# A change to a kernel

A Trainium2 kernel in Tile. Each change is traced through the code before it is run; then its result is given, and at the end why.

## The kernel

This version passes the check below.

~~~python
import math
from contextlib import ExitStack
import concourse.bass as bass
import concourse.tile as tile
from concourse import mybir
from concourse.masks import make_identity
from concourse._compat import with_exitstack
F32 = mybir.dt.float32
I32 = mybir.dt.int32
F32R = mybir.dt.float32r
AF = mybir.ActivationFunctionType
ALU = mybir.AluOpType
AX = mybir.AxisListType
P = 128
H = 16
HD = 8
G = 4
SL = H // G
W = 32
NEG = -1e30
LN_EPS = 1e-5
RMS_EPS = 1e-6
TOPK_EPS = 1e-9
LOOPS = 2
TOP_K = 2
@with_exitstack
def kernel_body(
    ctx: ExitStack,
    tc: tile.TileContext,
    x: bass.AP,
    a0_wq: bass.AP,
    a0_wk: bass.AP,
    a0_wv: bass.AP,
    f0_gate: bass.AP,
    f0_up: bass.AP,
    f0_down: bass.AP,
    a1_wq: bass.AP,
    a1_wk: bass.AP,
    a1_wv: bass.AP,
    a1_gq: bass.AP,
    a1_bq: bass.AP,
    a1_gk: bass.AP,
    a1_bk: bass.AP,
    a1_wo: bass.AP,
    a1_bo: bass.AP,
    f1_norm: bass.AP,
    f1_router: bass.AP,
    f1_w1: bass.AP,
    f1_w3: bass.AP,
    f1_w2: bass.AP,
    out: bass.AP,
):
    nc = tc.nc
    B, S, D = x.shape
    NT = S // P
    HID = f0_gate.shape[0]
    NHC = HID // P
    E, _, F = f1_w1.shape
    NFC = F // P
    assert D == P and S == 512 and NT == 4 and NFC == 2
    const = ctx.enter_context(tc.tile_pool(name="const", bufs=1))
    wpool = ctx.enter_context(tc.tile_pool(name="wpool", bufs=1))
    pads = ctx.enter_context(tc.tile_pool(name="pads", bufs=1))
    xs = ctx.enter_context(tc.tile_pool(name="xs", bufs=2))
    work = ctx.enter_context(tc.tile_pool(name="work", bufs=2))
    small = ctx.enter_context(tc.tile_pool(name="small", bufs=2))
    ps_w = ctx.enter_context(tc.tile_pool(name="ps_w", bufs=3, space=bass.MemoryType.PSUM))
    ps_a = ctx.enter_context(tc.tile_pool(name="ps_a", bufs=2, space=bass.MemoryType.PSUM))
    def wide(name):
        return ps_w.tile([P, 2, 512], F32, tag="wide", name=name)
    def acc_tile(name):
        return ps_a.tile([P, 512], F32, tag="acc", name=name)
    ident = const.tile([P, P], F32, name="ident")
    make_identity(nc, ident)
    mhalf = const.tile([P, NT], F32, name="mhalf")
    nc.gpsimd.memset(mhalf, -0.5)
    ones_r = const.tile([P, P], F32R, name="ones_r")
    nc.gpsimd.memset(ones_r.bitcast(F32), 1.0)
    maskw = const.tile([P, S], F32, name="maskw")
    nc.gpsimd.memset(maskw, 0.0)
    nc.gpsimd.affine_select(
        out=maskw[:, S - P : S], in_=maskw[:, S - P : S], pattern=[[-1, P]],
        compare_op=ALU.is_ge, fill=NEG, base=0, channel_multiplier=1,
    )
    before = const.tile([P, E, E], F32, name="before")
    nc.gpsimd.memset(before, 1.0)
    nc.gpsimd.affine_select(
        out=before, in_=before, pattern=[[1, E], [-1, E]],
        compare_op=ALU.is_gt, fill=0.0, base=0, channel_multiplier=0,
    )
    def load_x(b):
        xt = xs.tile([P, NT, D], F32, tag="x0", name=f"x0_{b}")
        nc.sync.dma_start(xt, x[b].rearrange("(t p) d -> p t d", p=P))
        return xt
    next_x = load_x(0)
    def row(src, n, name):
        t = const.tile([P, n], F32, name=name)
        nc.scalar.dma_start(t, src.unsqueeze(0).to_broadcast([P, n]))
        return t
    def transposed(dst, blocks):
        for i in range(0, len(blocks), 4):
            part = blocks[i : i + 4]
            pt = wide("pt_w")
            for j, blk in enumerate(part):
                nc.tensor.transpose(pt[:, 0, j * P : (j + 1) * P], blk, ident)
            nc.vector.tensor_copy(dst[:, i * P : (i + len(part)) * P], pt[:, 0, : len(part) * P])
    def attn_weights(ws, name):
        raw = work.tile([P, len(ws), D], F32, tag="e", name=f"raw_{name}", bufs=4)
        for i, w in enumerate(ws):
            (nc.sync, nc.scalar)[i % 2].dma_start(raw[:, i, :], w)
        t = wpool.tile([P, len(ws) * D], F32, name=f"wT_{name}")
        transposed(t, [raw[:, i, :] for i in range(len(ws))])
        return t
    w0T = attn_weights([a0_wq, a0_wk, a0_wv], "a0")
    def int_weights(w, nblk, name):
        raw = work.tile([P, nblk, P], I32, tag="qkn", name=f"rawi_{name}", bufs=1)
        nc.sync.dma_start(raw, w)
        fl = work.tile([P, nblk, P], F32, tag="sq", name=f"rawf_{name}", bufs=1)
        nc.vector.tensor_copy(fl, raw)
        nc.vector.tensor_scalar(fl, fl, 1.0 / 127.0, None, ALU.mult)
        t = wpool.tile([P, nblk * P], F32, name=f"wT_{name}")
        transposed(t, [fl[:, i, :] for i in range(nblk)])
        return t
    wgT = int_weights(f0_gate.rearrange("(c p) d -> p c d", p=P), NHC, "gate")
    wuT = int_weights(f0_up.rearrange("(c p) d -> p c d", p=P), NHC, "up")
    wdT = int_weights(f0_down.rearrange("d (c h) -> d c h", h=P), NHC, "down")
    w1T = attn_weights([a1_wq, a1_wk, a1_wv, a1_wo], "a1")
    w1_heads = w1T[:, : 2 * D].rearrange("p (h d) -> p h d", d=HD)
    w1_mean = small.tile([P, 2 * H], F32, tag="wmean", name="w1_mean", bufs=1)
    nc.vector.tensor_reduce(w1_mean, w1_heads, AX.X, ALU.add)
    nc.vector.scalar_tensor_tensor(
        w1_heads, w1_mean.unsqueeze(2).to_broadcast([P, 2 * H, HD]), -1.0 / HD, w1_heads, ALU.mult, ALU.add
    )
    bo_r = row(a1_bo, D, "bo_r")
    norm_r = row(f1_norm, D, "norm_r")
    gains = const.tile([P, 2, H, HD], F32, name="gains")
    shifts = const.tile([P, 2, H, HD], F32, name="shifts")
    for i, (g, b) in enumerate(((a1_gq, a1_bq), (a1_gk, a1_bk))):
        for dst, src in ((gains, g), (shifts, b)):
            r = row(src, HD, f"row_{src.name if hasattr(src, 'name') else ''}{i}_{dst is gains}")
            nc.vector.tensor_copy(dst[:, i], r.unsqueeze(1).to_broadcast([P, H, HD]))
    router_sb = wpool.tile([P, E], F32, name="router_sb")
    nc.scalar.dma_start(router_sb, f1_router)
    w1_sb = wpool.tile([P, E, F], F32, name="w1_sb")
    w3_sb = wpool.tile([P, E, F], F32, name="w3_sb")
    w2_sb = wpool.tile([P, E, NFC, D], F32, name="w2_sb")
    nc.sync.dma_start(w1_sb, f1_w1.rearrange("e d f -> d e f"))
    nc.scalar.dma_start(w3_sb, f1_w3.rearrange("e d f -> d e f"))
    nc.sync.dma_start(w2_sb.rearrange("p e c d -> p (e c) d"), f1_w2.rearrange("e (c p) d -> p (e c) d", p=P))
    mps = [pads.tile([P, NT * G, W], F32, name=f"mpad{k}") for k in range(2)]
    for t in mps:
        nc.gpsimd.memset(t, 0.0)
    qkv_pads = []
    for i in range(2):
        qk = pads.tile([P, 2, NT, H, W], F32, name=f"qk{i}")
        vp = pads.tile([P, NT, H, W], F32, name=f"vpad{i}")
        nc.gpsimd.memset(vp, 0.0)
        nc.gpsimd.memset(vp.rearrange("p t h w -> p (t h) w")[:, :, HD : HD + 1], 1.0)
        qkv_pads.append((qk, vp))
    def rsqrt(dst, src, n):
        nc.gpsimd.tensor_tensor(dst, src, mhalf[:, :n], ALU.pow)
    def layernorm(src, name, tag="xn", bufs=2):
        st = small.tile([P, NT, 6], F32, tag="st", name=f"st_{name}")
        mv = small.tile([P, NT, 2], F32, tag="mv", name=f"mv_{name}")
        for t in range(NT):
            nc.vector.bn_stats(st[:, t, :], src[:, t, :])
        for t in range(NT):
            nc.vector.bn_aggr(mv[:, t, :], st[:, t, :])
        rs = small.tile([P, NT], F32, tag="rs", name=f"rs_{name}")
        nc.gpsimd.tensor_scalar(rs, mv[:, :, 1], LN_EPS, None, ALU.add)
        rsqrt(rs, rs, NT)
        xn = work.tile([P, NT, D], F32, tag=tag, name=f"{tag}_{name}", bufs=bufs)
        for t in range(NT):
            nc.vector.tensor_scalar(
                xn[:, t, :], src[:, t, :], mv[:, t, 0:1], rs[:, t : t + 1], ALU.subtract, ALU.mult
            )
        return xn
    def feature_major(src, name, tag="xT"):
        pt = wide(f"pt_{name}")
        for t in range(NT):
            nc.tensor.transpose(pt[:, 0, t * P : (t + 1) * P], src[:, t, :], ident)
        xT = work.tile([P, S], F32, tag=tag, name=f"{tag}_{name}")
        nc.scalar.copy(xT, pt[:, 0, :])
        return xT
    def project(xT, wT, name):
        qk, v = wide(f"pj_{name}"), acc_tile(f"pv_{name}")
        for t in range(NT):
            for i, dst in enumerate((qk[:, 0], qk[:, 1], v)):
                nc.tensor.matmul(
                    dst[:, t * P : (t + 1) * P], xT[:, t * P : (t + 1) * P], wT[:, i * D : (i + 1) * D],
                    start=True, stop=True,
                )
        return qk, v
    def put_v(v, vp):
        nc.scalar.copy(
            vp.rearrange("p t h w -> p (t h) w")[:, :, :HD], v.rearrange("p (r d) -> p r d", d=HD)
        )
    def put_halves(src, qk):
        rows = qk.rearrange("p i t h (a w) -> p i (t h) a w", a=2)
        q = src[0].unsqueeze(2).to_broadcast([P, NT * H * HD, 2])
        nc.scalar.copy(rows[:, 0, :, 0, :].bitcast(F32R), q)
        nc.vector.tensor_tensor(rows[:, 0, :, 1, :].bitcast(F32R), q, rows[:, 0, :, 0, :], ALU.subtract)
        k = src[1].rearrange("p (r d) -> p r d", d=HD).unsqueeze(2).to_broadcast([P, NT * H, 2, HD])
        parts = qk[:, 1].rearrange("p t h (a d c) -> p (t h a) d c", a=2, c=2)
        nc.scalar.copy(parts[:, :, :, 0].bitcast(F32R), k)
        nc.vector.tensor_tensor(parts[:, :, :, 1].bitcast(F32R), k, parts[:, :, :, 0], ALU.subtract)
    def rsqrt_newton(y, x, n, name):
        t = small.tile([P, n], F32, tag="nwt", name=f"nwt_{name}")
        nc.vector.tensor_scalar(t.bitcast(I32), x.bitcast(I32), 1, None, ALU.logical_shift_right)
        nc.vector.tensor_scalar(y.bitcast(I32), t.bitcast(I32), -1.0, float(0x5F3759DF), ALU.mult, ALU.add)
        for _ in range(3):
            nc.vector.scalar_tensor_tensor(t, x, -0.5, y, ALU.mult, ALU.mult)
            nc.vector.tensor_tensor(t, t, y, ALU.mult)
            nc.vector.scalar_tensor_tensor(y, t, 1.5, y, ALU.add, ALU.mult)
    def put_qk_normed(pj, qk, name):
        n = 2 * NT * H
        src = pj.rearrange("p i (r d) -> p (i r) d", d=HD)
        sq = work.tile([P, n, HD], F32, tag="sq", name=f"sq_{name}", bufs=1)
        nc.scalar.activation(sq, src, AF.Square)
        var = small.tile([P, n], F32, tag="lnv", name=f"lnv_{name}")
        nc.vector.tensor_reduce(var, sq, AX.X, ALU.add)
        nc.vector.tensor_scalar(var, var, 1.0 / HD, LN_EPS, ALU.mult, ALU.add)
        rs = small.tile([P, n], F32, tag="lnr", name=f"lnr_{name}")
        rsqrt_newton(rs, var, n, name)
        rows = work.tile([P, n, HD], F32, tag="qkn", name=f"qkn_{name}", bufs=1)
        nc.vector.tensor_tensor(rows, src, rs.unsqueeze(2).to_broadcast([P, n, HD]), ALU.mult)
        by_token = rows.rearrange("p (i t h) d -> p i t (h d)", i=2, t=NT)
        for i in range(2):
            for vec, op in ((gains, ALU.mult), (shifts, ALU.add)):
                v = vec[:, i].rearrange("p h d -> p (h d)").unsqueeze(1).to_broadcast([P, NT, D])
                nc.gpsimd.tensor_tensor(by_token[:, i], by_token[:, i], v, op)
        flat = rows.rearrange("p (i r) d -> p i (r d)", i=2)
        put_halves((flat[:, 0], flat[:, 1]), qk)
    def attention(qk, vp, o, causal, scale, name):
        def first(s, state):
            pt = wide(f"pqk_{name}_{s}")
            for i in range(2):
                for t in range(NT):
                    src = qk[:, i, t, s * G : (s + 1) * G].rearrange("p g w -> p (g w)")
                    nc.tensor.transpose(pt[:, i, t * P : (t + 1) * P], src, ident)
            qkT = work.tile([P, 2, S], F32R, tag="qkT", name=f"qkT_{name}_{s}")
            nc.scalar.copy(qkT, pt)
            yield
            mx = small.tile([P, NT, G], F32, tag="mx", name=f"mx_{name}_{s}")
            for t in range(NT):
                n = (t + 1) * P if causal else S
                for gp in range(G // 2):
                    sc = wide(f"s1_{name}_{s}_{t}_{gp}")
                    for j in range(2):
                        r = (2 * gp + j) * W
                        nc.tensor.matmul(
                            sc[:, j, :n], qkT[r : r + W, 0, t * P : (t + 1) * P], qkT[r : r + W, 1, :n],
                            start=True, stop=True,
                        )
                    if not causal:
                        nc.vector.tensor_reduce(mx[:, t, 2 * gp : 2 * gp + 2], sc, AX.X, ALU.max)
                    else:
                        for j in range(2):
                            junk = work.tile([P, S], F32, tag="junk", name=f"junk_{name}_{s}_{t}_{gp}_{j}", bufs=1)
                            nc.vector.tensor_tensor_reduce(
                                out=junk[:, :n], in0=sc[:, j, :n], in1=maskw[:, S - n :],
                                scale=1.0, scalar=-3.0e38, op0=ALU.add, op1=ALU.max,
                                accum_out=mx[:, t, 2 * gp + j : 2 * gp + j + 1],
                            )
                    yield
            mp = mps[s % 2]
            mxf = mx.rearrange("p t g -> p (t g)")
            nc.vector.tensor_scalar(mp[:, :, 0].bitcast(F32R), mxf, -1.0, None, ALU.mult)
            nc.vector.scalar_tensor_tensor(
                mp[:, :, 1].bitcast(F32R), mxf, -1.0, mp[:, :, 0], ALU.mult, ALU.subtract
            )
            pm = wide(f"pm_{name}_{s}")
            for t in range(NT):
                nc.tensor.transpose(
                    pm[:, 0, t * P : (t + 1) * P],
                    mp[:, t * G : (t + 1) * G, :].rearrange("p g w -> p (g w)"), ident,
                )
            qmT = work.tile([P, S], F32R, tag="qmT", name=f"qmT_{name}_{s}")
            nc.scalar.copy(qmT, pm[:, 0, :])
            state[s] = (qkT, qmT)
            yield
        def second(s, state):
            qkT, qmT = state.pop(s)
            acc = acc_tile(f"acc_{name}_{s}")
            for c in range(NT):
                q0 = c * P if causal else 0
                es = [None, None]
                for gp in (1, 0):
                    sc = wide(f"s2_{name}_{s}_{c}_{gp}")
                    for j in range(2):
                        r = (2 * gp + j) * W
                        nc.tensor.matmul(
                            sc[:, j, q0:], qkT[r : r + W, 1, c * P : (c + 1) * P], qkT[r : r + W, 0, q0:],
                            start=True, stop=False,
                        )
                    for j in range(2):
                        r = (2 * gp + j) * W
                        nc.tensor.matmul(
                            sc[:, j, q0:], ones_r[r : r + 2, :], qmT[r : r + 2, q0:], start=False, stop=True
                        )
                    e = work.tile([P, 2, S], F32, tag="e", name=f"e_{name}_{s}_{c}_{gp}", bufs=4)
                    nc.scalar.activation(e[:, :, q0:], sc[:, :, q0:], AF.Exp, scale=scale)
                    if causal:
                        nc.gpsimd.affine_select(
                            out=e[:, :, q0 : q0 + P], in_=e[:, :, q0 : q0 + P], pattern=[[0, 2], [1, P]],
                            compare_op=ALU.is_ge, fill=0.0, base=0, channel_multiplier=-1,
                        )
                    es[gp] = e
                    yield
                for g in range(G):
                    nc.tensor.matmul(
                        acc[g * W : (g + 1) * W, q0:], vp[:, c, s * G + g, :], es[g // 2][:, g % 2, q0:],
                        start=(c == 0), stop=(c == NT - 1),
                    )
                yield
            oT = work.tile([P, S], F32, tag="oT", name=f"oT_{name}_{s}")
            nc.scalar.copy(oT, acc)
            po = wide(f"po_{name}_{s}")
            for t in range(NT):
                nc.tensor.transpose(po[:, 0, t * P : (t + 1) * P], oT[:, t * P : (t + 1) * P], ident)
            heads = po[:, 0, :].rearrange("p (t g w) -> p (t g) w", g=G, w=W)
            rden = small.tile([P, NT * G], F32, tag="rden", name=f"rden_{name}_{s}")
            nc.vector.reciprocal(rden, heads[:, :, HD])
            nc.vector.tensor_tensor(
                o[:, :, s * G * HD : (s + 1) * G * HD].rearrange("p t (g d) -> p t g d", d=HD),
                heads[:, :, :HD].rearrange("p (t g) d -> p t g d", g=G),
                rden.rearrange("p (t g) -> p t g", g=G).unsqueeze(3).to_broadcast([P, NT, G, HD]),
                ALU.mult,
            )
            yield
        state = {}
        for s in range(SL + 1):
            live = []
            if s < SL:
                live.append(first(s, state))
            if s > 0:
                live.append(second(s - 1, state))
            while live:
                for g in list(live):
                    try:
                        next(g)
                        yield
                    except StopIteration:
                        live.remove(g)
    def front(b, xt, result):
        qk, vp = qkv_pads[0]
        xn = layernorm(xt, f"a{b}")
        xT = feature_major(xn, f"a{b}")
        yield
        pj, pv = project(xT, w0T, f"a{b}")
        put_halves((pj[:, 0], pj[:, 1]), qk)
        put_v(pv, vp)
        yield
        o = work.tile([P, NT, D], F32, tag="o", name=f"o_a{b}")
        yield from attention(qk, vp, o, False, 1.0 / math.sqrt(D), f"a{b}")
        x1 = xs.tile([P, NT, D], F32, tag="x1", name=f"x1_{b}")
        nc.gpsimd.tensor_tensor(x1, xt, o, ALU.add)
        xn = layernorm(x1, f"f{b}")
        xT = feature_major(xn, f"f{b}")
        yield
        hT = work.tile([P, NHC, S], F32, tag="hT", name=f"hT_{b}", bufs=1)
        for c in range(NHC):
            gu = wide(f"gu_{b}_{c}")
            nc.tensor.matmul(gu[:, 0, :], wgT[:, c * P : (c + 1) * P], xT, start=True, stop=True)
            nc.tensor.matmul(gu[:, 1, :], wuT[:, c * P : (c + 1) * P], xT, start=True, stop=True)
            th = work.tile([P, S], F32, tag="th", name=f"th_{b}_{c}")
            nc.scalar.activation(th, gu[:, 0, :], AF.Tanh, scale=0.5)
            nc.vector.scalar_tensor_tensor(th, th, 1.0, gu[:, 0, :], ALU.add, ALU.mult)
            nc.vector.tensor_tensor(hT[:, c, :], th, gu[:, 1, :], ALU.mult)
            yield
        po = acc_tile(f"fo_{b}")
        for t in range(NT):
            for c in range(NHC):
                nc.tensor.matmul(
                    po[:, t * P : (t + 1) * P], hT[:, c, t * P : (t + 1) * P], wdT[:, c * P : (c + 1) * P],
                    start=(c == 0), stop=(c == NHC - 1),
                )
        x2 = xs.tile([P, NT, D], F32, tag="x2", name=f"x2_{b}")
        nc.vector.scalar_tensor_tensor(
            x2.rearrange("p t d -> p (t d)"), po, 0.5, x1.rearrange("p t d -> p (t d)"), ALU.mult, ALU.add
        )
        yield
        qk, vp = qkv_pads[1]
        xn = layernorm(x2, f"c{b}")
        xT = feature_major(xn, f"c{b}")
        yield
        pj, pv = project(xT, w1T, f"c{b}")
        put_v(pv, vp)
        put_qk_normed(pj, qk, f"c{b}")
        yield
        o = work.tile([P, NT, D], F32, tag="o", name=f"o_c{b}")
        yield from attention(qk, vp, o, True, 1.0, f"c{b}")
        x2b = work.tile([P, NT, D], F32, tag="x2b", name=f"x2b_{b}", bufs=1)
        nc.gpsimd.tensor_tensor(x2b, x2, bo_r.unsqueeze(1).to_broadcast([P, NT, D]), ALU.add)
        oT = feature_major(o, f"o{b}")
        po = acc_tile(f"ao_{b}")
        for t in range(NT):
            nc.tensor.matmul(
                po[:, t * P : (t + 1) * P], oT[:, t * P : (t + 1) * P], w1T[:, 3 * D : 4 * D], start=True, stop=True
            )
        x3 = xs.tile([P, NT, D], F32, tag="x3", name=f"x3_{b}")
        nc.vector.tensor_tensor(
            x3.rearrange("p t d -> p (t d)"), po, x2b.rearrange("p t d -> p (t d)"), ALU.add
        )
        result.append(x3)
        yield
    def route(zT, name):
        n = NT * E
        pl = wide(f"pl_{name}")
        for t in range(NT):
            nc.tensor.matmul(
                pl[:, 0, t * E : (t + 1) * E], zT[:, t * P : (t + 1) * P], router_sb, start=True, stop=True
            )
        logits = pl[:, 0, :n].rearrange("p (t e) -> p t e", e=E)
        stat = small.tile([P, NT], F32, tag="stat", name=f"stat_{name}")
        nc.vector.tensor_reduce(stat, logits, AX.X, ALU.max)
        sc = small.tile([P, NT, E], F32, tag="score", name=f"score_{name}")
        nc.vector.tensor_tensor(sc, logits, stat.unsqueeze(2).to_broadcast([P, NT, E]), ALU.subtract)
        nc.scalar.activation(sc, sc, AF.Exp)
        tot = small.tile([P, NT], F32, tag="tot", name=f"tot_{name}")
        nc.vector.tensor_reduce(tot, sc, AX.X, ALU.add)
        nc.vector.reciprocal(tot, tot)
        nc.vector.tensor_tensor(sc, sc, tot.unsqueeze(2).to_broadcast([P, NT, E]), ALU.mult)
        mine = sc.unsqueeze(3).to_broadcast([P, NT, E, E])
        other = sc.unsqueeze(2).to_broadcast([P, NT, E, E])
        gt = small.tile([P, NT, E, E], F32, tag="gt", name=f"gt_{name}")
        eq = small.tile([P, NT, E, E], F32, tag="eq", name=f"eq_{name}")
        nc.vector.tensor_tensor(gt, other, mine, ALU.is_gt)
        nc.vector.tensor_tensor(eq, other, mine, ALU.is_equal)
        eqf = eq.rearrange("p t e j -> p t (e j)")
        nc.vector.tensor_tensor(
            eqf, eqf, before.rearrange("p e j -> p (e j)").unsqueeze(1).to_broadcast([P, NT, E * E]), ALU.mult
        )
        nc.vector.tensor_tensor(gt, gt, eq, ALU.add)
        rank = small.tile([P, NT, E], F32, tag="rank", name=f"rank_{name}")
        nc.vector.tensor_reduce(rank, gt, AX.X, ALU.add)
        cw = small.tile([P, NT, E], F32, tag="cw", name=f"cw_{name}")
        nc.vector.scalar_tensor_tensor(cw, rank, TOP_K - 0.5, sc, ALU.is_lt, ALU.mult)
        top = small.tile([P, NT], F32, tag="top", name=f"top_{name}")
        nc.vector.tensor_reduce(top, cw, AX.X, ALU.add)
        nc.vector.tensor_scalar(top, top, TOPK_EPS, None, ALU.add)
        nc.vector.reciprocal(top, top)
        nc.vector.scalar_tensor_tensor(
            cw, cw, 0.5, top.unsqueeze(2).to_broadcast([P, NT, E]), ALU.mult, ALU.mult
        )
        return cw
    def experts(b, x3):
        z = layernorm(x3, f"m{b}", tag="z0", bufs=1)
        yield
        for loop in range(LOOPS):
            name = f"m{b}_{loop}"
            ss = small.tile([P, NT], F32, tag="ss", name=f"ss_{name}")
            sq = work.tile([P, D], F32, tag="zsq", name=f"zsq_{name}", bufs=1)
            for t in range(NT):
                nc.scalar.activation(sq, z[:, t, :], AF.Square, accum_out=ss[:, t : t + 1])
            nc.gpsimd.tensor_scalar(ss, ss, 1.0 / D, RMS_EPS, ALU.mult, ALU.add)
            rsqrt(ss, ss, NT)
            zn = work.tile([P, NT, D], F32, tag="zn", name=f"zn_{name}")
            for t in range(NT):
                nc.vector.scalar_tensor_tensor(
                    zn[:, t, :], z[:, t, :], ss[:, t : t + 1], norm_r, ALU.mult, ALU.mult
                )
            zT = feature_major(zn, name, tag="zT")
            yield
            cw = route(zT, name)
            yield
            znew = xs.tile([P, NT, D], F32, tag="z", name=f"z_{name}")
            def down(e, h):
                po = acc_tile(f"eo_{name}_{e}")
                for t in range(NT):
                    for c in range(NFC):
                        nc.tensor.matmul(
                            po[:, t * P : (t + 1) * P], h[:, c, t * P : (t + 1) * P], w2_sb[:, e, c, :],
                            start=(c == 0), stop=(c == NFC - 1),
                        )
                base = z if e == 0 else znew
                for t in range(NT):
                    nc.vector.scalar_tensor_tensor(
                        znew[:, t, :], po[:, t * P : (t + 1) * P], cw[:, t, e : e + 1], base[:, t, :],
                        ALU.mult, ALU.add,
                    )
            pending = None
            for e in range(E):
                pg = wide(f"pg_{name}_{e}")
                pu = wide(f"pu_{name}_{e}")
                for w_sb, pt in ((w1_sb, pg), (w3_sb, pu)):
                    for c in range(NFC):
                        nc.tensor.matmul(
                            pt[:, c, :], w_sb[:, e, c * P : (c + 1) * P], zT, start=True, stop=True
                        )
                h = work.tile([P, NFC, S], F32, tag="h", name=f"h_{name}_{e}", bufs=3)
                nc.scalar.activation(h, pg, AF.Tanh, scale=0.5)
                nc.vector.scalar_tensor_tensor(h, h, 1.0, pg, ALU.add, ALU.mult)
                nc.vector.tensor_tensor(h, h, pu, ALU.mult)
                if pending is not None:
                    down(*pending)
                pending = (e, h)
                yield
            down(*pending)
            z = znew
            yield
        res = work.tile([P, NT, D], F32, tag="zn", name=f"res_{b}")
        nc.gpsimd.tensor_tensor(res, x3, z, ALU.add)
        nc.sync.dma_start(out[b].rearrange("(t p) d -> p t d", p=P), res)
    def advance(steps):
        return next(steps, "ended") != "ended"
    FRONT_STEPS, EXPERT_STEPS = 200, LOOPS * (E + 3) + 1
    back = iter(())
    for b in range(B):
        xt = next_x
        if b + 1 < B:
            next_x = load_x(b + 1)
        result = []
        n = done = 0
        for _ in front(b, xt, result):
            n += 1
            while done * FRONT_STEPS < n * EXPERT_STEPS and advance(back):
                done += 1
        while advance(back):
            pass
        back = experts(b, result[0])
    while advance(back):
        pass
_INS = [
    "L0_attn_x", "L0_attn_Wq", "L0_attn_Wk", "L0_attn_Wv",
    "L0_ffn_w_gate", "L0_ffn_w_up", "L0_ffn_w_down",
    "L1_attn_Wq", "L1_attn_Wk", "L1_attn_Wv", "L1_attn_gq", "L1_attn_bq", "L1_attn_gk", "L1_attn_bk",
    "L1_attn_Wo", "L1_attn_bo",
    "L1_ffn_norm_w", "L1_ffn_router_w", "L1_ffn_w1", "L1_ffn_w3", "L1_ffn_w2",
]
def kernel(**inputs):
    import numpy as _np
    import concourse.bacc as _bacc
    import concourse.tile as _tile
    from concourse import mybir as _mybir
    from concourse.bass_utils import run_bass_kernel_spmd as _run
    nc = _bacc.Bacc("TRN2", target_bir_lowering=False, num_devices=1)
    arrays, args = {}, []
    for name in _INS:
        a = _np.ascontiguousarray(inputs[name])
        arrays[f"in_{name}_dram"] = a
        args.append(nc.dram_tensor(f"in_{name}_dram", a.shape, _mybir.dt.from_np(a.dtype), kind="ExternalInput").ap())
    shape = tuple(inputs["L0_attn_x"].shape)
    args.append(nc.dram_tensor("out_0_dram", shape, _mybir.dt.float32, kind="ExternalOutput").ap())
    with _tile.TileContext(nc) as tc:
        kernel_body(tc, *args)
    r = _run(nc, [arrays], core_ids=[0])
    return r.results[0]["out_0_dram"]
~~~

## The check

Each version is built for the chip and then run in the instruction-level simulator with its race detector on. The run must end, and the outputs must be finite and agree with the reference within bounds. A version can fail by a data race, a semaphore race, a deadlock, NaN or inf, wrong values, a read of memory that it has not written, or a refusal by the build. The simulator fills memory that was never written with NaN and refuses most reads of bytes that still belong to an earlier tile. Tile gives a tile its slot at its first write; tiles of one tag take their slots in the order in which the code first writes them, while other ready work may be reordered; a deadlock over slots is found when the kernel is built.

## Change 1, to the kernel above

~~~diff
--- before.py
+++ after.py
@@ -17,7 +17,7 @@
 G = 4
 SL = H // G
 W = 32
-NEG = -1e30
+NEG = -(2.0 ** 100)
 LN_EPS = 1e-5
 RMS_EPS = 1e-6
 TOPK_EPS = 1e-9
@@ -76,18 +76,19 @@
     nc.gpsimd.memset(mhalf, -0.5)
     ones_r = const.tile([P, P], F32R, name="ones_r")
     nc.gpsimd.memset(ones_r.bitcast(F32), 1.0)
-    maskw = const.tile([P, S], F32, name="maskw")
-    nc.gpsimd.memset(maskw, 0.0)
+    ident_r = const.tile([P, P], F32R, name="ident_r")
+    nc.vector.tensor_copy(ident_r, ident)
+    later_f = work.tile([P, P], F32, tag="xT", name="later_f")
+    nc.gpsimd.memset(later_f, 0.0)
     nc.gpsimd.affine_select(
-        out=maskw[:, S - P : S], in_=maskw[:, S - P : S], pattern=[[-1, P]],
+        out=later_f, in_=later_f, pattern=[[-1, P]],
         compare_op=ALU.is_ge, fill=NEG, base=0, channel_multiplier=1,
     )
-    before = const.tile([P, E, E], F32, name="before")
-    nc.gpsimd.memset(before, 1.0)
-    nc.gpsimd.affine_select(
-        out=before, in_=before, pattern=[[1, E], [-1, E]],
-        compare_op=ALU.is_gt, fill=0.0, base=0, channel_multiplier=0,
-    )
+    later = const.tile([P, P], F32R, name="later")
+    nc.vector.tensor_copy(later, later_f)
+    order = const.tile([P, E], F32, name="order")
+    for e in range(E):
+        nc.gpsimd.memset(order[:, e : e + 1], float(E - e))
     def load_x(b):
         xt = xs.tile([P, NT, D], F32, tag="x0", name=f"x0_{b}")
         nc.sync.dma_start(xt, x[b].rearrange("(t p) d -> p t d", p=P))
@@ -105,7 +106,7 @@
                 nc.tensor.transpose(pt[:, 0, j * P : (j + 1) * P], blk, ident)
             nc.vector.tensor_copy(dst[:, i * P : (i + len(part)) * P], pt[:, 0, : len(part) * P])
     def attn_weights(ws, name):
-        raw = work.tile([P, len(ws), D], F32, tag="e", name=f"raw_{name}", bufs=4)
+        raw = work.tile([P, len(ws), D], F32, tag="e_a", name=f"raw_{name}", bufs=3)
         for i, w in enumerate(ws):
             (nc.sync, nc.scalar)[i % 2].dma_start(raw[:, i, :], w)
         t = wpool.tile([P, len(ws) * D], F32, name=f"wT_{name}")
@@ -113,9 +114,9 @@
         return t
     w0T = attn_weights([a0_wq, a0_wk, a0_wv], "a0")
     def int_weights(w, nblk, name):
-        raw = work.tile([P, nblk, P], I32, tag="qkn", name=f"rawi_{name}", bufs=1)
+        raw = work.tile([P, nblk, P], I32, tag="e_c", name=f"rawi_{name}", bufs=3)
         nc.sync.dma_start(raw, w)
-        fl = work.tile([P, nblk, P], F32, tag="sq", name=f"rawf_{name}", bufs=1)
+        fl = work.tile([P, nblk, P], F32, tag="e_c", name=f"rawf_{name}", bufs=3)
         nc.vector.tensor_copy(fl, raw)
         nc.vector.tensor_scalar(fl, fl, 1.0 / 127.0, None, ALU.mult)
         t = wpool.tile([P, nblk * P], F32, name=f"wT_{name}")
@@ -175,15 +176,15 @@
                 xn[:, t, :], src[:, t, :], mv[:, t, 0:1], rs[:, t : t + 1], ALU.subtract, ALU.mult
             )
         return xn
-    def feature_major(src, name, tag="xT"):
+    def feature_major(src, name, tag="xT", bufs=2):
         pt = wide(f"pt_{name}")
         for t in range(NT):
             nc.tensor.transpose(pt[:, 0, t * P : (t + 1) * P], src[:, t, :], ident)
-        xT = work.tile([P, S], F32, tag=tag, name=f"{tag}_{name}")
+        xT = work.tile([P, S], F32, tag=tag, name=f"{tag}_{name}", bufs=bufs)
         nc.scalar.copy(xT, pt[:, 0, :])
         return xT
     def project(xT, wT, name):
-        qk, v = wide(f"pj_{name}"), acc_tile(f"pv_{name}")
+        qk, v = wide(f"pj_{name}"), wide(f"pv_{name}")[:, 0]
         for t in range(NT):
             for i, dst in enumerate((qk[:, 0], qk[:, 1], v)):
                 nc.tensor.matmul(
@@ -215,14 +216,14 @@
     def put_qk_normed(pj, qk, name):
         n = 2 * NT * H
         src = pj.rearrange("p i (r d) -> p (i r) d", d=HD)
-        sq = work.tile([P, n, HD], F32, tag="sq", name=f"sq_{name}", bufs=1)
+        both = work.tile([P, 2, n, HD], F32, tag="big", name=f"both_{name}", bufs=1)
+        sq, rows = both[:, 0], both[:, 1]
         nc.scalar.activation(sq, src, AF.Square)
         var = small.tile([P, n], F32, tag="lnv", name=f"lnv_{name}")
         nc.vector.tensor_reduce(var, sq, AX.X, ALU.add)
         nc.vector.tensor_scalar(var, var, 1.0 / HD, LN_EPS, ALU.mult, ALU.add)
         rs = small.tile([P, n], F32, tag="lnr", name=f"lnr_{name}")
         rsqrt_newton(rs, var, n, name)
-        rows = work.tile([P, n, HD], F32, tag="qkn", name=f"qkn_{name}", bufs=1)
         nc.vector.tensor_tensor(rows, src, rs.unsqueeze(2).to_broadcast([P, n, HD]), ALU.mult)
         by_token = rows.rearrange("p (i t h) d -> p i t (h d)", i=2, t=NT)
         for i in range(2):
@@ -231,39 +232,35 @@
                 nc.gpsimd.tensor_tensor(by_token[:, i], by_token[:, i], v, op)
         flat = rows.rearrange("p (i r) d -> p i (r d)", i=2)
         put_halves((flat[:, 0], flat[:, 1]), qk)
-    def attention(qk, vp, o, causal, scale, name):
+    def attention(qk, vp, mp, o, causal, scale, stream, name):
+        def heads_of(n):
+            return [(0, 1, 2, 3)] if n <= 256 else [(0, 1), (2, 3)]
+        def slots(t, hs, n):
+            return t.rearrange("p b (h n) -> p (b h) n", n=256)[:, :, :n] if len(hs) == 4 else t[:, :, :n]
         def first(s, state):
             pt = wide(f"pqk_{name}_{s}")
             for i in range(2):
                 for t in range(NT):
                     src = qk[:, i, t, s * G : (s + 1) * G].rearrange("p g w -> p (g w)")
                     nc.tensor.transpose(pt[:, i, t * P : (t + 1) * P], src, ident)
-            qkT = work.tile([P, 2, S], F32R, tag="qkT", name=f"qkT_{name}_{s}")
+            qkT = work.tile([P, 2, S], F32R, tag=f"qkT_{stream}", name=f"qkT_{name}_{s}")
             nc.scalar.copy(qkT, pt)
             yield
-            mx = small.tile([P, NT, G], F32, tag="mx", name=f"mx_{name}_{s}")
+            mx = small.tile([P, NT, G], F32, tag=f"mx_{stream}", name=f"mx_{name}_{s}")
             for t in range(NT):
                 n = (t + 1) * P if causal else S
-                for gp in range(G // 2):
-                    sc = wide(f"s1_{name}_{s}_{t}_{gp}")
-                    for j in range(2):
-                        r = (2 * gp + j) * W
+                for hs in heads_of(n):
+                    sc = slots(wide(f"s1_{name}_{s}_{t}_{hs[0]}"), hs, n)
+                    for j, g in enumerate(hs):
                         nc.tensor.matmul(
-                            sc[:, j, :n], qkT[r : r + W, 0, t * P : (t + 1) * P], qkT[r : r + W, 1, :n],
-                            start=True, stop=True,
+                            sc[:, j, :], qkT[g * W : (g + 1) * W, 0, t * P : (t + 1) * P],
+                            qkT[g * W : (g + 1) * W, 1, :n], start=True, stop=not causal,
                         )
-                    if not causal:
-                        nc.vector.tensor_reduce(mx[:, t, 2 * gp : 2 * gp + 2], sc, AX.X, ALU.max)
-                    else:
-                        for j in range(2):
-                            junk = work.tile([P, S], F32, tag="junk", name=f"junk_{name}_{s}_{t}_{gp}_{j}", bufs=1)
-                            nc.vector.tensor_tensor_reduce(
-                                out=junk[:, :n], in0=sc[:, j, :n], in1=maskw[:, S - n :],
-                                scale=1.0, scalar=-3.0e38, op0=ALU.add, op1=ALU.max,
-                                accum_out=mx[:, t, 2 * gp + j : 2 * gp + j + 1],
-                            )
+                    if causal:
+                        for j in range(len(hs)):
+                            nc.tensor.matmul(sc[:, j, n - P :], ident_r, later, start=False, stop=True)
+                    nc.vector.tensor_reduce(mx[:, t, hs[0] : hs[-1] + 1], sc, AX.X, ALU.max)
                     yield
-            mp = mps[s % 2]
             mxf = mx.rearrange("p t g -> p (t g)")
             nc.vector.tensor_scalar(mp[:, :, 0].bitcast(F32R), mxf, -1.0, None, ALU.mult)
             nc.vector.scalar_tensor_tensor(
@@ -275,7 +272,7 @@
                     pm[:, 0, t * P : (t + 1) * P],
                     mp[:, t * G : (t + 1) * G, :].rearrange("p g w -> p (g w)"), ident,
                 )
-            qmT = work.tile([P, S], F32R, tag="qmT", name=f"qmT_{name}_{s}")
+            qmT = work.tile([P, S], F32R, tag=f"qmT_{stream}", name=f"qmT_{name}_{s}")
             nc.scalar.copy(qmT, pm[:, 0, :])
             state[s] = (qkT, qmT)
             yield
@@ -284,42 +281,44 @@
             acc = acc_tile(f"acc_{name}_{s}")
             for c in range(NT):
                 q0 = c * P if causal else 0
-                es = [None, None]
-                for gp in (1, 0):
-                    sc = wide(f"s2_{name}_{s}_{c}_{gp}")
-                    for j in range(2):
-                        r = (2 * gp + j) * W
+                n = S - q0
+                es = {}
+                for hs in heads_of(n):
+                    sc = slots(wide(f"s2_{name}_{s}_{c}_{hs[0]}"), hs, n)
+                    for j, g in enumerate(hs):
                         nc.tensor.matmul(
-                            sc[:, j, q0:], qkT[r : r + W, 1, c * P : (c + 1) * P], qkT[r : r + W, 0, q0:],
-                            start=True, stop=False,
+                            sc[:, j, :], qkT[g * W : (g + 1) * W, 1, c * P : (c + 1) * P],
+                            qkT[g * W : (g + 1) * W, 0, q0:], start=True, stop=False,
                         )
-                    for j in range(2):
-                        r = (2 * gp + j) * W
+                    for j, g in enumerate(hs):
                         nc.tensor.matmul(
-                            sc[:, j, q0:], ones_r[r : r + 2, :], qmT[r : r + 2, q0:], start=False, stop=True
+                            sc[:, j, :], ones_r[g * W : g * W + 2, :], qmT[g * W : g * W + 2, q0:],
+                            start=False, stop=True,
                         )
-                    e = work.tile([P, 2, S], F32, tag="e", name=f"e_{name}_{s}_{c}_{gp}", bufs=4)
-                    nc.scalar.activation(e[:, :, q0:], sc[:, :, q0:], AF.Exp, scale=scale)
+                    e = work.tile([P, 2, S], F32, tag=f"e_{stream}", name=f"e_{name}_{s}_{c}_{hs[0]}", bufs=3)
+                    e = slots(e, hs, n)
+                    nc.scalar.activation(e, sc, AF.Exp, scale=scale)
                     if causal:
                         nc.gpsimd.affine_select(
-                            out=e[:, :, q0 : q0 + P], in_=e[:, :, q0 : q0 + P], pattern=[[0, 2], [1, P]],
+                            out=e[:, :, :P], in_=e[:, :, :P], pattern=[[0, len(hs)], [1, P]],
                             compare_op=ALU.is_ge, fill=0.0, base=0, channel_multiplier=-1,
                         )
-                    es[gp] = e
+                    for j, g in enumerate(hs):
+                        es[g] = e[:, j, :]
                     yield
                 for g in range(G):
                     nc.tensor.matmul(
-                        acc[g * W : (g + 1) * W, q0:], vp[:, c, s * G + g, :], es[g // 2][:, g % 2, q0:],
+                        acc[g * W : (g + 1) * W, q0:], vp[:, c, s * G + g, :], es[g],
                         start=(c == 0), stop=(c == NT - 1),
                     )
                 yield
-            oT = work.tile([P, S], F32, tag="oT", name=f"oT_{name}_{s}")
+            oT = work.tile([P, S], F32, tag=f"oT_{stream}", name=f"oT_{name}_{s}", bufs=1)
             nc.scalar.copy(oT, acc)
             po = wide(f"po_{name}_{s}")
             for t in range(NT):
                 nc.tensor.transpose(po[:, 0, t * P : (t + 1) * P], oT[:, t * P : (t + 1) * P], ident)
             heads = po[:, 0, :].rearrange("p (t g w) -> p (t g) w", g=G, w=W)
-            rden = small.tile([P, NT * G], F32, tag="rden", name=f"rden_{name}_{s}")
+            rden = small.tile([P, NT * G], F32, tag=f"rden_{stream}", name=f"rden_{name}_{s}")
             nc.vector.reciprocal(rden, heads[:, :, HD])
             nc.vector.tensor_tensor(
                 o[:, :, s * G * HD : (s + 1) * G * HD].rearrange("p t (g d) -> p t g d", d=HD),
@@ -351,14 +350,14 @@
         put_halves((pj[:, 0], pj[:, 1]), qk)
         put_v(pv, vp)
         yield
-        o = work.tile([P, NT, D], F32, tag="o", name=f"o_a{b}")
-        yield from attention(qk, vp, o, False, 1.0 / math.sqrt(D), f"a{b}")
-        x1 = xs.tile([P, NT, D], F32, tag="x1", name=f"x1_{b}")
+        o = work.tile([P, NT, D], F32, tag="o_a", name=f"o_a{b}", bufs=1)
+        yield from attention(qk, vp, mps[0], o, False, 1.0 / math.sqrt(D), "a", f"a{b}")
+        x1 = xs.tile([P, NT, D], F32, tag="x1", name=f"x1_{b}", bufs=1)
         nc.gpsimd.tensor_tensor(x1, xt, o, ALU.add)
         xn = layernorm(x1, f"f{b}")
         xT = feature_major(xn, f"f{b}")
         yield
-        hT = work.tile([P, NHC, S], F32, tag="hT", name=f"hT_{b}", bufs=1)
+        hT = work.tile([P, 4, S], F32, tag="big", name=f"hT_{b}", bufs=1)
         for c in range(NHC):
             gu = wide(f"gu_{b}_{c}")
             nc.tensor.matmul(gu[:, 0, :], wgT[:, c * P : (c + 1) * P], xT, start=True, stop=True)
@@ -368,7 +367,7 @@
             nc.vector.scalar_tensor_tensor(th, th, 1.0, gu[:, 0, :], ALU.add, ALU.mult)
             nc.vector.tensor_tensor(hT[:, c, :], th, gu[:, 1, :], ALU.mult)
             yield
-        po = acc_tile(f"fo_{b}")
+        po = wide(f"fo_{b}")[:, 0]
         for t in range(NT):
             for c in range(NHC):
                 nc.tensor.matmul(
@@ -379,7 +378,9 @@
         nc.vector.scalar_tensor_tensor(
             x2.rearrange("p t d -> p (t d)"), po, 0.5, x1.rearrange("p t d -> p (t d)"), ALU.mult, ALU.add
         )
-        yield
+        result.append(x2)
+        yield
+    def middle(b, x2, result):
         qk, vp = qkv_pads[1]
         xn = layernorm(x2, f"c{b}")
         xT = feature_major(xn, f"c{b}")
@@ -388,12 +389,12 @@
         put_v(pv, vp)
         put_qk_normed(pj, qk, f"c{b}")
         yield
-        o = work.tile([P, NT, D], F32, tag="o", name=f"o_c{b}")
-        yield from attention(qk, vp, o, True, 1.0, f"c{b}")
+        o = work.tile([P, NT, D], F32, tag="o_c", name=f"o_c{b}", bufs=1)
+        yield from attention(qk, vp, mps[1], o, True, 1.0, "c", f"c{b}")
         x2b = work.tile([P, NT, D], F32, tag="x2b", name=f"x2b_{b}", bufs=1)
         nc.gpsimd.tensor_tensor(x2b, x2, bo_r.unsqueeze(1).to_broadcast([P, NT, D]), ALU.add)
         oT = feature_major(o, f"o{b}")
-        po = acc_tile(f"ao_{b}")
+        po = wide(f"ao_{b}")[:, 0]
         for t in range(NT):
             nc.tensor.matmul(
                 po[:, t * P : (t + 1) * P], oT[:, t * P : (t + 1) * P], w1T[:, 3 * D : 4 * D], start=True, stop=True
@@ -421,21 +422,22 @@
         nc.vector.tensor_reduce(tot, sc, AX.X, ALU.add)
         nc.vector.reciprocal(tot, tot)
         nc.vector.tensor_tensor(sc, sc, tot.unsqueeze(2).to_broadcast([P, NT, E]), ALU.mult)
-        mine = sc.unsqueeze(3).to_broadcast([P, NT, E, E])
-        other = sc.unsqueeze(2).to_broadcast([P, NT, E, E])
-        gt = small.tile([P, NT, E, E], F32, tag="gt", name=f"gt_{name}")
-        eq = small.tile([P, NT, E, E], F32, tag="eq", name=f"eq_{name}")
-        nc.vector.tensor_tensor(gt, other, mine, ALU.is_gt)
-        nc.vector.tensor_tensor(eq, other, mine, ALU.is_equal)
-        eqf = eq.rearrange("p t e j -> p t (e j)")
-        nc.vector.tensor_tensor(
-            eqf, eqf, before.rearrange("p e j -> p (e j)").unsqueeze(1).to_broadcast([P, NT, E * E]), ALU.mult
-        )
-        nc.vector.tensor_tensor(gt, gt, eq, ALU.add)
-        rank = small.tile([P, NT, E], F32, tag="rank", name=f"rank_{name}")
-        nc.vector.tensor_reduce(rank, gt, AX.X, ALU.add)
         cw = small.tile([P, NT, E], F32, tag="cw", name=f"cw_{name}")
-        nc.vector.scalar_tensor_tensor(cw, rank, TOP_K - 0.5, sc, ALU.is_lt, ALU.mult)
+        rest, sel = sc, None
+        for k in range(TOP_K):
+            key = small.tile([P, NT, E], F32, tag="key", name=f"key_{name}_{k}")
+            nc.vector.tensor_reduce(stat, rest, AX.X, ALU.max)
+            nc.vector.tensor_tensor(key, rest, stat.unsqueeze(2).to_broadcast([P, NT, E]), ALU.is_equal)
+            nc.vector.tensor_tensor(key, key, order.unsqueeze(1).to_broadcast([P, NT, E]), ALU.mult)
+            nc.vector.tensor_reduce(stat, key, AX.X, ALU.max)
+            nc.vector.tensor_tensor(key, key, stat.unsqueeze(2).to_broadcast([P, NT, E]), ALU.is_equal)
+            if k == 0:
+                rest = small.tile([P, NT, E], F32, tag="rest", name=f"rest_{name}")
+                nc.vector.scalar_tensor_tensor(rest, key, -2.0, sc, ALU.mult, ALU.add)
+                sel = key
+            else:
+                nc.vector.tensor_tensor(key, key, sel, ALU.add)
+                nc.vector.tensor_tensor(cw, key, sc, ALU.mult)
         top = small.tile([P, NT], F32, tag="top", name=f"top_{name}")
         nc.vector.tensor_reduce(top, cw, AX.X, ALU.add)
         nc.vector.tensor_scalar(top, top, TOPK_EPS, None, ALU.add)
@@ -460,13 +462,13 @@
                 nc.vector.scalar_tensor_tensor(
                     zn[:, t, :], z[:, t, :], ss[:, t : t + 1], norm_r, ALU.mult, ALU.mult
                 )
-            zT = feature_major(zn, name, tag="zT")
+            zT = feature_major(zn, name, tag="zT", bufs=1)
             yield
             cw = route(zT, name)
             yield
             znew = xs.tile([P, NT, D], F32, tag="z", name=f"z_{name}")
             def down(e, h):
-                po = acc_tile(f"eo_{name}_{e}")
+                po = wide(f"eo_{name}_{e}")[:, 0]
                 for t in range(NT):
                     for c in range(NFC):
                         nc.tensor.matmul(
@@ -481,46 +483,47 @@
                     )
             pending = None
             for e in range(E):
-                pg = wide(f"pg_{name}_{e}")
-                pu = wide(f"pu_{name}_{e}")
-                for w_sb, pt in ((w1_sb, pg), (w3_sb, pu)):
-                    for c in range(NFC):
-                        nc.tensor.matmul(
-                            pt[:, c, :], w_sb[:, e, c * P : (c + 1) * P], zT, start=True, stop=True
-                        )
-                h = work.tile([P, NFC, S], F32, tag="h", name=f"h_{name}_{e}", bufs=3)
-                nc.scalar.activation(h, pg, AF.Tanh, scale=0.5)
-                nc.vector.scalar_tensor_tensor(h, h, 1.0, pg, ALU.add, ALU.mult)
-                nc.vector.tensor_tensor(h, h, pu, ALU.mult)
+                h = work.tile([P, NFC, S], F32, tag="h", name=f"h_{name}_{e}")
+                for c in range(NFC):
+                    gu = wide(f"pg_{name}_{e}_{c}")
+                    for i, w_sb in enumerate((w1_sb, w3_sb)):
+                        nc.tensor.matmul(gu[:, i, :], w_sb[:, e, c * P : (c + 1) * P], zT, start=True, stop=True)
+                    nc.scalar.activation(h[:, c, :], gu[:, 0, :], AF.Tanh, scale=0.5)
+                    nc.vector.scalar_tensor_tensor(h[:, c, :], h[:, c, :], 1.0, gu[:, 0, :], ALU.add, ALU.mult)
+                    nc.vector.tensor_tensor(h[:, c, :], h[:, c, :], gu[:, 1, :], ALU.mult)
+                    yield
                 if pending is not None:
                     down(*pending)
+                    yield
                 pending = (e, h)
-                yield
             down(*pending)
             z = znew
             yield
         res = work.tile([P, NT, D], F32, tag="zn", name=f"res_{b}")
         nc.gpsimd.tensor_tensor(res, x3, z, ALU.add)
         nc.sync.dma_start(out[b].rearrange("(t p) d -> p t d", p=P), res)
-    def advance(steps):
-        return next(steps, "ended") != "ended"
-    FRONT_STEPS, EXPERT_STEPS = 200, LOOPS * (E + 3) + 1
-    back = iter(())
-    for b in range(B):
-        xt = next_x
-        if b + 1 < B:
-            next_x = load_x(b + 1)
-        result = []
-        n = done = 0
-        for _ in front(b, xt, result):
-            n += 1
-            while done * FRONT_STEPS < n * EXPERT_STEPS and advance(back):
-                done += 1
-        while advance(back):
-            pass
-        back = experts(b, result[0])
-    while advance(back):
-        pass
+    FRONT, MIDDLE, BACK = 99, 83, LOOPS * (3 * E + 3) + 2
+    def beside(stages):
+        done = [0.0] * len(stages)
+        live = list(range(len(stages)))
+        while live:
+            i = min(live, key=lambda k: done[k])
+            if next(stages[i][0], "ended") == "ended":
+                live.remove(i)
+            done[i] += 1.0 / stages[i][1]
+    x2s, x3s = {}, {}
+    for b in range(B + 2):
+        stages = []
+        if b < B:
+            xt = next_x
+            if b + 1 < B:
+                next_x = load_x(b + 1)
+            stages.append((front(b, xt, x2s.setdefault(b, [])), FRONT))
+        if 0 <= b - 1 < B:
+            stages.append((middle(b - 1, x2s.pop(b - 1)[0], x3s.setdefault(b - 1, [])), MIDDLE))
+        if 0 <= b - 2 < B:
+            stages.append((experts(b - 2, x3s.pop(b - 2)[0]), BACK))
+        beside(stages)
 _INS = [
     "L0_attn_x", "L0_attn_Wq", "L0_attn_Wk", "L0_attn_Wv",
     "L0_ffn_w_gate", "L0_ffn_w_up", "L0_ffn_w_down",
~~~

### Trace

1. The diff in order.
- `NEG` becomes -(2^100). `maskw` and `before` go; `ident_r`, `later_f` (tag `xT`), `later` and `order` come.
- Raw weights move to tags `e_a` and `e_c`, three slots each.
- `feature_major` gains `bufs`. `pv`, `fo`, `ao` and `eo` move from the `acc` tag to `wide`.
- `sq` and `rows` become halves of `both`, tag `big`, shared with `hT`.
- `attention` gets `heads_of` and `slots`, which put four heads in one `wide` tile when n <= 256. The causal mask is added by a matmul, and tags become per stream.
- `front` is split into `front` and `middle`. Top-k is rewritten.
- `experts` uses one `wide` tile per chunk. `beside` drives three stages.

2. Constants. `later_f` is zeroed, then selected in place: p - j >= 0 keeps 0, else NEG, so keys after the query are masked. `tensor_copy` writes `later` and `ident_r` before any reader; -2^100 and 1.0 are powers of two, so a reduced-precision copy does not disturb them. `ident_r`.T @ `later` is `later`, with queries on partitions and keys on columns, which matches `sc`. `order` is written column by column for all E. This closes.

3. Raw weights. `rawi` and `rawf` take turns in three `e_c` slots. Each pair is finished when its transposes are done, so six tiles pass through with no tile waiting on a later one.

4. Tag `big`, one slot. `both` is 2 x 128 x 8 floats = 8 KiB per partition; `hT` is 4 x 512 floats = 8 KiB. HID is not printed. FRONT = 99 agrees with NHC = 3: 1 + 1 + 92 + 1 + 3 + 1 yields. Index c then stays below 4. Could the two users block each other? `both` is first written and fully read within step 2 of `middle`, while `hT` lives in the last steps of `front`. The pacing keeps them apart. MIDDLE = 83 against 80 counted calls, and BACK's extra LOOPS, only weight the pacing in `beside`.

5. PSUM slots. `wide` holds 3 x 2 banks and `acc` 2 x 1: 8 banks. The greatest need inside one step is `pj` with `pv`, two `wide` tiles, both read before the yield. No `wide` tile is kept across a yield. `acc` stays live across yields, one per attention stream, and there are two streams. No cycle shows here.

6. `slots`. For four heads, "p b (h n) -> p (b h) n" with n=256 places head 0 in bank 0 columns 0-255, head 1 in bank 0 columns 256-511, head 2 in bank 1 columns 0-255 and head 3 in bank 1 columns 256-511. For two heads each head has its own bank. Earlier code always gave one head one bank. `e` uses the same layout: 4 x 256 floats fits [P, 2, 512].

7. Does sharing a bank harm the accumulation in `second`? Non-causal has n = 512 always, so two heads and separate banks. Causal runs c = 0 (n = 512, two heads), c = 1 (n = 384, two heads), c = 2 (n = 256, four heads) and c = 3 (n = 128, four heads). At c = 2 the issue order is:
- head 0, `start=True, stop=False`, bank 0 columns 0-255, all four quadrants;
- head 1, `start=True, stop=False`, bank 0 columns 256-511;
- heads 2 and 3, the same in bank 1;
- then `ones_r` by `qmT`, `start=False, stop=True`, for heads 0 to 3.

The Trainium skill's PSUM page states that a `first_mm` matmul clears the written-bits of the whole 2 KiB bank on each quadrant it writes, whatever columns it covers, and that a later matmul without `first_mm` overwrites where the bit is clear. Head 1's start therefore clears head 0's bits while head 0's group is open. Head 0's data survives, but its `start=False` matmul finds clear bits and replaces q.k with -m. Head 1 keeps its bits and adds correctly. Head 3's start does the same to head 2.

8. Effect. At c = 2 and c = 3 local heads 0 and 2 of each of the four slices get e = exp(-m) instead of exp(s - m). The m used is sound there: those queries are 256-511, whose maxima come from t = 2 and t = 3, two heads in separate banks. So e is finite, but each weight loses its key-dependent score, in eight of sixteen heads, for queries 256-511 over keys 256-511. The denominator uses the same e, so it does not cancel the error.

9. The same pattern in `first`. At t = 0 (n = 128) and t = 1 (n = 256) four heads share banks, and the `ident_r`/`later` matmul with `start=False` overwrites head 0's and head 2's last 128 columns with the mask. At t = 0 their maximum becomes 0; at t = 1 it is the larger of 0 and the first block's maximum. That value is only the softmax shift, and q and k are normalised over 8 elements, so this alone would nearly cancel and not overflow. The harm stays with step 8.

10. Could the shared bank fail as a conflict first? Heads 0 and 1 take K rows 0-31 and 32-63, so they are different row tiles writing one bank x quadrant. The Trainium skill's PSUM page warns that such writes raise a collision on the chip when they overlap. Tile leaves two TensorE writes in queue order only. Whether the simulator's detector reports a pair on one engine cannot be read from the printed lines, so this stays possible, while the overwrite follows from issue order.

11. Top-k. `stat` is the maximum, `key` marks ties, times `order` picks the lowest index; `rest` = sc - 2 on the winner, below every probability. The second trip adds `sel`; two `key` slots hold both. `cw` is written at k = 1, before `top` reads it.

12. Stage buffers. `x2` and `x3` have two slots each: one being written and one being read by the next stage. `x1` has one slot, and its last read, in the `x2` line, precedes the next batch's write. Each stream has its own `mp`, zeroed at start; only columns 0 and 1 are rewritten, after tracked reads.

13. Forecast. Step 7 is met on every schedule, because matmuls keep program order and written-bits follow it; the result is finite and wrong. The row-tile bank conflict ranks second, as possible. Finite wrong values are the expected failure.

Verdict before the run: it gives wrong values (chance of passing: 5 in 100).

### Result

The version failed with a data race.

~~~text
PsumBankConflict: PSUM bank conflict (core 0): PE WRITE(s1_c0_0_0_0_1002) and the earlier PE WRITE(s1_c0_0_0_0_1002) both use PSUM bank 2, partitions 0-31, and nothing orders them: the earlier instruction is PE instruction #425 and engine PE is only synchronized with PE instructions through #423. PSUM collision: two Tensor Engine matmuls from different row tiles (stationary operands at SBUF partitions 0 and 32, tiling mode 32x128) write the same PSUM bank quadrant (partitions 0-127 and 0-127) without ordering. The PE array runs different row tiles of one tiling mode concurrently; on trn2 this is NRT error 1004 (PSUM_COLLISION) at 4 or more fp32 columns per matmul and silently wrong sums at 1-2 columns.
Prior Instruction I-1003 :  PE Matmult wait:S[Activation_49]>=63 out=[dt.float32@s1_c0_0_0_0_1002_set:[[1024, 128], [1, 128]]] in=[dt.float32r@qkT_c0_0_994_set+512:[[1024, 32], [1, 128]], dt.float32r@qkT_c0_0_994_set:[[1024, 32], [1, 128]]] start_tensor_calc=True stop_tensor_calc=False tile_size=(32, 128) tile_position=(0, 0) 
Current Instruction I-1004 :  PE Matmult out=[dt.float32@s1_c0_0_0_0_1002_set+256:[[1024, 128], [1, 128]]] in=[dt.float32r@qkT_c0_0_994_set+33280:[[1024, 32], [1, 128]], dt.float32r@qkT_c0_0_994_set+32768:[[1024, 32], [1, 128]]] start_tensor_calc=True stop_tensor_calc=False tile_size=(32, 128) tile_position=(32, 0) 
~~~

## Trying a fix

Step 10 found it: `s1_c0_0_0_0_1002` is the four-head tile of `first` at t = 0, where heads 0 and 1, stationary at partitions 0 and 32, write bank 2 unordered. `heads_of` must give each head a bank, which also cures steps 7 and 9.

~~~diff
--- before.py
+++ after.py
@@ -235,5 +235,5 @@
     def attention(qk, vp, mp, o, causal, scale, stream, name):
         def heads_of(n):
-            return [(0, 1, 2, 3)] if n <= 256 else [(0, 1), (2, 3)]
+            return [(0, 1), (2, 3)]
         def slots(t, hs, n):
             return t.rearrange("p b (h n) -> p (b h) n", n=256)[:, :, :n] if len(hs) == 4 else t[:, :, :n]
~~~

Two heads per `wide` tile leave one head per bank, so neither the row tiles nor the written-bits of two heads meet. The mask matmul uses all 128 rows, another tiling mode than the 32-row scores, and is the main doubt. Causal steps rise from 76 to 92 for four slices, which only shifts pacing; three `e_c` slots suffice, as three `e_a` slots do for the other stream. Chance of passing: 85 in 100.

The patched version passed the check.

The run confirms that one head per bank passes, mask matmul included; it does not test the cures of steps 7 and 9 apart, and the patched version was not run on a chip. The patch cures the fault and adds no order. It gives up the four-head tiles for n <= 256, each with one reduction in `first` or one `Exp` in `second`. The four-head branch of `slots` is now dead, and `MIDDLE` stays 83 against 96 counted calls.

## Why change 1 failed

The deciding rule, in the message and on the Trainium skill's PSUM page, is that software must order two row tiles of one tiling mode writing one bank and quadrant; Tile gives queue order only. Before the change each head of a pair had its own bank of the `wide` tile. A chip would be harmed too: the writes are wide enough for the measured error.

The trace in hindsight. Step 10 stopped short. It found the row tiles of heads 0 and 1 in one bank, but ended "Whether the simulator's detector reports a pair on one engine cannot be read from the printed lines, so this stays possible". The check lists a race detector, and the rule that step 10 cites leaves the ordering to software. The two matmuls are adjacent in the code with nothing but queue order between them, so the race was the failure to expect. It shows in `first`, before the `second` code that step 7 blamed.

Step 13 is the false step: it ranked the conflict second and expected finite wrong values, but the run ended in the race. The overwrite of steps 7 to 9 follows from the written-bits rule, but no run shows its values. The patched version lacks it, because each bank then holds one head's group. Step 6 noted "Earlier code always gave one head one bank". That holds for the score tiles, and it is what protected them; in `acc` four heads share one bank, each in its own quadrant.

To carry over. When a change packs several outputs into one PSUM bank, compare the start partitions of the stationary operands: matmuls from different row tiles of one tiling mode into one bank and quadrant race when only queue order stands between them, even though both are on TensorE and their columns are disjoint.
